# GRU recurrence: three-word hidden-state layout, state update folded into one scan, chunk-wise state split and reordered vector work

A Trainium2 kernel in raw Bass, reviewed for correctness before it was run.

## The reference

~~~python
import numpy as np
import jax
import jax.numpy as jnp
def _softmax(x, axis=-1):
    return jax.nn.softmax(x, axis=axis)
def _gelu(x):
    return jax.nn.gelu(x, approximate=True)
def _silu(x):
    return jax.nn.silu(x)
def _sigmoid(x):
    return jax.nn.sigmoid(x)
def _layernorm(x, axis=-1, eps=1e-05):
    m = jnp.mean(x, axis=axis, keepdims=True)
    v = jnp.var(x, axis=axis, keepdims=True)
    return (x - m) / jnp.sqrt(v + eps)
def _scatter_add(tgt, idx, src, axis=0):
    return tgt.at[idx].add(src)
def _segment_sum(src, seg, n):
    return jax.ops.segment_sum(src, seg, n)
kernel_name = 'mk_cond_resid_d2_seqx_r4_0b37c4'
def setup_inputs(seed: int=0):
    np.random.seed(seed)
    _w = jnp.asarray
    def _rec_inputs():
        import jax
        import jax.numpy as jnp
        _rk = jax.random.key(seed)
        x = -0.000125 + 0.9999 * jax.random.normal(jax.random.fold_in(_rk, 1), (8, 256, 256), jnp.float32)
        _lenS = 256 - jax.random.randint(jax.random.fold_in(_rk, 7), (8,), 0, max(1, 256 // 4) + 1, jnp.int32)
        _lenS2 = 256 - jax.random.randint(jax.random.fold_in(_rk, 8), (8,), 0, max(1, 256 // 4) + 1, jnp.int32)
        cond_1024 = 0.00513981 + 1.0024 * jax.random.normal(jax.random.fold_in(_rk, 11), (8, 256), jnp.float32)
        return (x, cond_1024)
    x, cond_1024 = _rec_inputs()
    def _L0_cond_setup():
        import jax, jax.numpy as jnp
        import numpy as np
        IN_FEATURES = 256
        OUT_FEATURES = 256
        BATCH = 32
        SEQ = 256
        EPS = 1e-08
        key = jax.random.key(seed)
        k1, k2, k3 = jax.random.split(key, 3)
        Efou = jax.random.normal(k1, (BATCH, SEQ, IN_FEATURES), dtype=jnp.float32)
        y = jax.random.normal(k2, (BATCH, IN_FEATURES), dtype=jnp.float32)
        weight = jax.random.normal(k3, (IN_FEATURES, OUT_FEATURES), dtype=jnp.float32)
        return {'Efou': Efou, 'y': y, 'weight': weight}
    _L0_cond_all = _L0_cond_setup()
    _L0_cond_in = {k: v for k, v in _L0_cond_all.items() if k in ('weight',)}
    del _L0_cond_all
    def _L1_cond_setup():
        import jax, jax.numpy as jnp
        import numpy as np
        B, T, C = (64, 128, 256)
        key = jax.random.key(seed)
        ks = jax.random.split(key, 17)
        s_in = 1.0 / np.sqrt(C)
        def lin(kw, kb, fan_in):
            s = 1.0 / np.sqrt(fan_in)
            W = jax.random.uniform(kw, (C, fan_in), jnp.float32, -s, s)
            b = jax.random.uniform(kb, (C,), jnp.float32, -s, s)
            return (W, b)
        Wxz, bxz = lin(ks[0], ks[1], C)
        Whz, bhz = lin(ks[2], ks[3], C)
        Wxr, bxr = lin(ks[4], ks[5], C)
        Whr, bhr = lin(ks[6], ks[7], C)
        Wxh, bxh = lin(ks[8], ks[9], C)
        Whh, bhh = lin(ks[10], ks[11], C)
        Whq, bhq = lin(ks[12], ks[13], C)
        X = jax.random.normal(ks[14], (B, T, C), jnp.float32)
        h0 = jax.random.normal(ks[15], (B, C), jnp.float32)
        return {'X': X, 'h0': h0, 'Wxz': Wxz, 'bxz': bxz, 'Whz': Whz, 'bhz': bhz, 'Wxr': Wxr, 'bxr': bxr, 'Whr': Whr, 'bhr': bhr, 'Wxh': Wxh, 'bxh': bxh, 'Whh': Whh, 'bhh': bhh, 'Whq': Whq, 'bhq': bhq}
    _L1_cond_all = _L1_cond_setup()
    _L1_cond_in = {k: v for k, v in _L1_cond_all.items() if k in ('Wxz', 'bxz', 'Whz', 'bhz', 'Wxr', 'bxr', 'Whr', 'bhr', 'Wxh', 'bxh', 'Whh', 'bhh', 'Whq', 'bhq')}
    del _L1_cond_all
    return {'x': x, 'cond_1024': cond_1024, 'L0_cond_weight': _L0_cond_in['weight'], 'L1_cond_Wxz': _L1_cond_in['Wxz'], 'L1_cond_bxz': _L1_cond_in['bxz'], 'L1_cond_Whz': _L1_cond_in['Whz'], 'L1_cond_bhz': _L1_cond_in['bhz'], 'L1_cond_Wxr': _L1_cond_in['Wxr'], 'L1_cond_bxr': _L1_cond_in['bxr'], 'L1_cond_Whr': _L1_cond_in['Whr'], 'L1_cond_bhr': _L1_cond_in['bhr'], 'L1_cond_Wxh': _L1_cond_in['Wxh'], 'L1_cond_bxh': _L1_cond_in['bxh'], 'L1_cond_Whh': _L1_cond_in['Whh'], 'L1_cond_bhh': _L1_cond_in['bhh'], 'L1_cond_Whq': _L1_cond_in['Whq'], 'L1_cond_bhq': _L1_cond_in['bhq']}
def reference(x, cond_1024, L0_cond_weight, L1_cond_Wxz, L1_cond_bxz, L1_cond_Whz, L1_cond_bhz, L1_cond_Wxr, L1_cond_bxr, L1_cond_Whr, L1_cond_bhr, L1_cond_Wxh, L1_cond_bxh, L1_cond_Whh, L1_cond_bhh, L1_cond_Whq, L1_cond_bhq):
    import jax
    import jax.numpy as jnp
    def _L0_cond_ref(Efou, y, weight):
        import jax, jax.numpy as jnp
        import numpy as np
        IN_FEATURES = 256
        OUT_FEATURES = 256
        BATCH = 32
        SEQ = 256
        EPS = 1e-08
        scale = 1.0 / np.sqrt(np.float32(weight.shape[0]))
        ys = y * scale
        d = jax.lax.rsqrt(jnp.einsum('bi,io->bo', ys * ys, weight * weight) + EPS)
        out = jnp.einsum('bsi,io->bso', Efou * ys[:, None, :], weight) * d[:, None, :]
        return out
    def _L1_cond_ref(X, h0, Wxz, bxz, Whz, bhz, Wxr, bxr, Whr, bhr, Wxh, bxh, Whh, bhh, Whq, bhq):
        import jax, jax.numpy as jnp
        import numpy as np
        B, T, C = (64, 128, 256)
        Xz = jnp.einsum('btc,hc->tbh', X, Wxz) + bxz
        Xr = jnp.einsum('btc,hc->tbh', X, Wxr) + bxr
        Xh = jnp.einsum('btc,hc->tbh', X, Wxh) + bxh
        def step(H, xs):
            xz, xr, xh = xs
            Z = jax.nn.sigmoid(xz + H @ Whz.T + bhz)
            R = jax.nn.sigmoid(xr + H @ Whr.T + bhr)
            H_tilda = jnp.tanh(xh + R * H @ Whh.T + bhh)
            H_new = Z * H + (1.0 - Z) * H_tilda
            Y = H_new @ Whq.T + bhq
            return (H_new, Y)
        _, Ys = jax.lax.scan(step, h0, (Xz, Xr, Xh))
        return jnp.transpose(Ys, (1, 0, 2))
    x = x + _L0_cond_ref(x, cond_1024, L0_cond_weight)
    x = x + _L1_cond_ref(x, cond_1024, L1_cond_Wxz, L1_cond_bxz, L1_cond_Whz, L1_cond_bhz, L1_cond_Wxr, L1_cond_bxr, L1_cond_Whr, L1_cond_bhr, L1_cond_Wxh, L1_cond_bxh, L1_cond_Whh, L1_cond_bhh, L1_cond_Whq, L1_cond_bhq)
    return x
_drawn_inputs = setup_inputs
def setup_inputs(seed=0):
    import zlib
    import numpy as np
    out = dict(_drawn_inputs(seed))
    spreads = {}
    factors = {'L1_cond_bxz': 25.497,
     'L1_cond_Whz': 3.857,
     'L1_cond_bhz': 27.414,
     'L1_cond_Wxr': 21.502,
     'L1_cond_bxr': 64.0,
     'L1_cond_Whr': 50.116,
     'L1_cond_bhr': 64.0,
     'L1_cond_bxh': 5.111,
     'L1_cond_bhh': 5.653}
    for name, (base, spread) in spreads.items():
        noise = np.random.default_rng([zlib.crc32(name.encode()), seed]).standard_normal(out[name].shape)
        drawn = base * np.exp(spread * noise) if base else spread * noise
        out[name] = jnp.asarray(drawn.astype(out[name].dtype))
    for name, factor in factors.items():
        out[name] = (out[name] * factor).astype(out[name].dtype)
    return out
~~~

## The kernel before

This version passed the check below.

~~~python
import concourse.bass as bass
from concourse import mybir
from contextlib import ExitStack
def modulated_linear_then_gru(
    nc: bass.Bass,
    x_cm: bass.AP,
    cond_cm: bass.AP,
    w_mod_cm: bass.AP,
    w_in_cm: bass.AP,
    w_rec_cm: bass.AP,
    w_out_cm: bass.AP,
    gate_bias: bass.AP,
    out_bias: bass.AP,
    out: bass.AP,
):
    fp32 = mybir.dt.float32
    bf16 = mybir.dt.bfloat16
    ALU = mybir.AluOpType
    ACT = mybir.ActivationFunctionType
    P = 128
    KC = x_cm.shape[1]
    C = P * KC
    B = cond_cm.shape[2]
    T = x_cm.shape[2] // B
    BLOCK = 16
    BC = BLOCK * B
    BODY = 2 * BLOCK
    ITERS = T // BODY
    NB = T // BLOCK
    GROUPS = 4
    GC = T * B // GROUPS
    PARTS = 3
    R, Z, G = 0, 1, 2
    EPS = 1e-8
    SCALE = float(C) ** -0.5
    ctx = ExitStack()
    with ctx:
        def sb(name, shape, dt=fp32):
            return ctx.enter_context(nc.sbuf_tensor(name, shape, dt))
        def pb(name):
            return ctx.enter_context(nc.psum_tensor(name, [P, 512], fp32))
        def sem(name):
            return ctx.enter_context(nc.semaphore(name))
        x = sb("x", [P, KC, T * B])
        x1 = sb("x1", [P, KC, (1 + NB + 1) * BC])
        cond = sb("cond", [P, KC, B])
        w_mod = sb("w_mod", [P, KC, C])
        w_in = sb("w_in", [P, 3, KC, C])
        w_rec = sb("w_rec", [P, 3, KC, C])
        w_rest = sb("w_rest", [P, 3, KC, C])
        w_part = [sb(f"w_part{i}", [P, 3, KC, C], bf16) for i in range(PARTS)]
        w_out = sb("w_out", [P, KC, C])
        bq = sb("bq", [P, KC])
        bias = sb("bias", [96, 3, C])
        bias_hi = sb("bias_hi", [96, 3, C], bf16)
        bias_rest = sb("bias_rest", [96, 3, C])
        bias_mid = sb("bias_mid", [96, 3, C], bf16)
        bias_rest2 = sb("bias_rest2", [96, 3, C])
        bias_parts = sb("bias_parts", [96, 3, C], bf16)
        ones = sb("ones", [96, BC], bf16)
        ys = sb("ys", [P, KC, B])
        ys_sq = sb("ys_sq", [P, KC, B])
        w_mod_sq = sb("w_mod_sq", [P, KC, C])
        d_sq = sb("d_sq", [P, KC, B])
        minus_half = sb("minus_half", [P, KC, B])
        d = sb("d", [P, KC, B])
        xs = sb("xs", [P, KC, T, B])
        lin = sb("lin", [P, KC, T, B])
        hidden = sb("hidden", [P, KC, BODY, PARTS, B, 2])
        r_hidden = sb("r_hidden", [P, KC, PARTS, B])
        r_gate = sb("r_gate", [P, KC, B])
        z_sum = sb("z_sum", [P, KC, B])
        z_pre = sb("z_pre", [P, KC, B])
        z_gate = sb("z_gate", [P, KC, B])
        scan_mul = sb("scan_mul", [P, KC, B, 2])
        scan_add = sb("scan_add", [P, KC, B, 2])
        result = sb("result", [P, 2, KC, BC])
        hidden_bf = hidden[:, :, :, :, :, :].rearrange("p k s g b two -> p k s (g b two)").bitcast(bf16)
        r_hidden_bf = r_hidden[:, :, :, :].rearrange("p k g b -> p k (g b)").bitcast(bf16)
        def h_parts(k, slot, lo, hi):
            return hidden_bf[:, k, slot, 4 * B * lo + 3:4 * B * hi:4]
        def rh_parts(k, lo, hi):
            return r_hidden_bf[:, k, 2 * B * lo + 1:2 * B * hi:2]
        chunk_bank = [[pb(f"chunk_bank{p}{k}") for k in range(KC)] for p in range(2)]
        z_bank = [pb(f"z_bank{p}") for p in range(2)]
        z_rec_bank = pb("z_rec_bank")
        y_bank = pb("y_bank")
        lin_bank = [chunk_bank[1], [z_bank[1], y_bank]]
        def pre(parity, gate, m, lo, hi):
            if gate == Z:
                return z_bank[parity][:, m * BC + lo * B:m * BC + hi * B]
            at = 0 if gate == R else BC
            return chunk_bank[parity][m][:, at + lo * B:at + hi * B]
        ld_cond, ld_wmod, ld_bias, ld_bq = sem("ld_cond"), sem("ld_wmod"), sem("ld_bias"), sem("ld_bq")
        ld_x = [sem(f"ld_x{i}") for i in range(GROUPS)]
        ld_win, ld_wrec, ld_wout = sem("ld_win"), sem("ld_wrec"), sem("ld_wout")
        dve_step = sem("dve_step")
        ys_ready = sem("ys_ready")
        wsq_ready = sem("wsq_ready")
        dsq_ready = sem("dsq_ready")
        d_sq_ready = sem("d_sq_ready")
        exponent_ready = sem("exponent_ready")
        d_ready = sem("d_ready")
        bias_ready = sem("bias_ready")
        part_ready = sem("part_ready")
        rest_ready = sem("rest_ready")
        xs_ready = sem("xs_ready")
        linp_ready = sem("linp_ready")
        lin_ready = sem("lin_ready")
        x1_ready = sem("x1_ready")
        y_ready = sem("y_ready")
        res_ready = sem("res_ready")
        stored = [sem(f"stored{q}") for q in range(2)]
        pre_r = [sem(f"pre_r{k}") for k in range(KC)]
        rec_z = sem("rec_z")
        pre_g = [sem(f"pre_g{k}") for k in range(KC)]
        r_ready = [sem(f"r_ready{k}") for k in range(KC)]
        z_ready = sem("z_ready")
        g_ready = [sem(f"g_ready{k}") for k in range(KC)]
        rh_ready = [sem(f"rh_ready{k}") for k in range(KC)]
        rh_rest = sem("rh_rest")
        rh_rest2 = sem("rh_rest2")
        z_summed = sem("z_summed")
        pre_z = sem("pre_z")
        gates_ready = sem("gates_ready")
        h_ready = [sem(f"h_ready{k}") for k in range(KC)]
        h_rest = sem("h_rest")
        h_rest2 = sem("h_rest2")
        block = ctx.enter_context(nc.Block())
        @block.sync
        def _(sp):
            sp.dma_start(cond[:, :, :], cond_cm).then_inc(ld_cond, 16)
            for q in range(2):
                sp.sem_inc(stored[q], 16)
            sp.dma_start(x[:, :, 0:GC], x_cm[:, :, 0:GC]).then_inc(ld_x[0], 16)
            sp.dma_start(w_rec[:, :, :, :], w_rec_cm).then_inc(ld_wrec, 16)
            for i in range(1, GROUPS):
                at = slice(i * GC, (i + 1) * GC)
                sp.dma_start(x[:, :, at], x_cm[:, :, at]).then_inc(ld_x[i], 16)
            sp.dma_start(w_out[:, :, :], w_out_cm).then_inc(ld_wout, 16)
            def store(n, parity):
                sp.wait_ge(res_ready, (n + 1) * KC)
                sp.dma_start(out[:, :, bass.ds(n * BC, BC)], result[:, 1 - parity, :, :]
                             ).then_inc(stored[1 - parity], 16)
            with sp.Fori(0, ITERS) as it:
                for p in range(2):
                    store(it * 2 + p, p)
            store(NB, 0)
            sp.wait_ge(stored[0], 16 + 16 * ITERS)
            sp.wait_ge(stored[1], 16 + 16 * (ITERS + 1))
        @block.gpsimd
        def _(pool):
            nc.gpsimd.memset(minus_half[:, :, :], -0.5).then_inc(exponent_ready, 1)
            nc.gpsimd.memset(x1[:, :, 0:BC], 0.0)
            nc.gpsimd.memset(x1[:, :, (1 + NB) * BC:], 0.0).then_inc(x1_ready, 1)
            pool.wait_ge(exponent_ready, 1)
            pool.wait_ge(d_sq_ready, 1)
            nc.gpsimd.tensor_tensor(d[:, :, :], d_sq[:, :, :], minus_half[:, :, :], ALU.pow).then_inc(d_ready, 1)
            for i in range(GROUPS):
                pool.wait_ge(lin_ready, i + 1)
                for k in range(KC):
                    add = nc.gpsimd.tensor_tensor(
                        x1[:, k, BC + i * GC:BC + (i + 1) * GC],
                        lin[:, k, :, :].rearrange("p t b -> p (t b)")[:, i * GC:(i + 1) * GC],
                        x[:, k, i * GC:(i + 1) * GC], ALU.add)
                add.then_inc(x1_ready, 1)
        @block.scalar
        def _(act):
            act.dma_start(w_mod[:, :, :], w_mod_cm).then_inc(ld_wmod, 16)
            act.dma_start(bias[:, :, :], gate_bias).then_inc(ld_bias, 16)
            act.dma_start(w_in[:, :, :, :], w_in_cm).then_inc(ld_win, 16)
            act.dma_start(bq[:, :], out_bias).then_inc(ld_bq, 16)
            act.wait_ge(ld_wrec, 16)
            nc.scalar.activation(w_part[0][:, :, :, :], w_rec[:, :, :, :], ACT.Copy).then_inc(part_ready, 1)
            act.wait_ge(rest_ready, 1)
            nc.scalar.activation(w_part[1][:, :, :, :], w_rest[:, :, :, :], ACT.Copy).then_inc(part_ready, 1)
            with act.Fori(0, ITERS) as it:
                for s in range(BODY):
                    t = it * BODY + s
                    p, j = s // BLOCK, s % BLOCK
                    for k in range(KC):
                        act.wait_ge(pre_r[k], t + 1)
                        nc.scalar.activation(r_gate[:, k, :], pre(p, R, k, j, j + 1),
                                             ACT.Sigmoid).then_inc(r_ready[k], 1)
                    act.wait_ge(pre_z, t + 1)
                    nc.scalar.activation(z_gate[:, :, :], z_pre[:, :, :], ACT.Sigmoid).then_inc(z_ready, 1)
                    for k in range(KC):
                        act.wait_ge(pre_g[k], t + 1)
                        nc.scalar.activation(scan_add[:, k, :, 0], pre(p, G, k, j, j + 1),
                                             ACT.Tanh).then_inc(g_ready[k], 1)
        @block.vector
        def _(dve):
            done = [0]
            def own(ins):
                done[0] += 1
                ins.then_inc(dve_step, 1)
                dve.wait_ge(dve_step, done[0])
            def h_word(slot, part, k=slice(0, KC)):
                return hidden[:, k, slot, part, :, 1]
            def split_h(slot, t1):
                for k in range(KC):
                    dve.wait_ge(h_ready[k], t1)
                nc.vector.tensor_tensor(h_word(slot, 1), h_word(slot, 0), h_high(slot, 0), ALU.subtract
                                        ).then_inc(h_rest, 1)
                dve.wait_ge(h_rest, t1)
                nc.vector.tensor_tensor(h_word(slot, 2), h_word(slot, 1), h_high(slot, 1), ALU.subtract
                                        ).then_inc(h_rest2, 1)
            def h_high(slot, part):
                return hidden_bf[:, :, slot, 4 * B * part + 3:4 * B * (part + 1):4]
            dve.wait_ge(ld_cond, 16)
            own(nc.vector.tensor_scalar(ys[:, :, :], cond[:, :, :], SCALE, None, ALU.mult))
            nc.vector.tensor_tensor(ys_sq[:, :, :], ys[:, :, :], ys[:, :, :], ALU.mult).then_inc(ys_ready, 1)
            dve.wait_ge(ld_wmod, 16)
            nc.vector.tensor_tensor(w_mod_sq[:, :, :], w_mod[:, :, :], w_mod[:, :, :], ALU.mult).then_inc(wsq_ready, 1)
            def scale_x(i):
                dve.wait_ge(ld_x[i], 16)
                steps = slice(i * T // GROUPS, (i + 1) * T // GROUPS)
                for k in range(KC):
                    mul = nc.vector.tensor_tensor(
                        xs[:, k, steps, :], x[:, k, i * GC:(i + 1) * GC].rearrange("p (t b) -> p t b", b=B),
                        ys[:, k, :].unsqueeze(1).to_broadcast([P, T // GROUPS, B]), ALU.mult)
                mul.then_inc(xs_ready, 1)
            def modulate(i):
                dve.wait_ge(linp_ready, i + 1)
                steps = slice(i * T // GROUPS, (i + 1) * T // GROUPS)
                for k in range(KC):
                    mul = nc.vector.tensor_tensor(
                        lin[:, k, steps, :], lin_bank[i % 2][k][:, :].rearrange("p (t b) -> p t b", b=B),
                        d[:, k, :].unsqueeze(1).to_broadcast([P, T // GROUPS, B]), ALU.mult)
                mul.then_inc(lin_ready, 1)
            scale_x(0)
            own(nc.vector.memset(hidden[:, :, :, :, :, :], 0.0))
            for k in range(KC):
                nc.vector.tensor_copy(h_word(BODY - 1, 0, k), cond[:, k, :]).then_inc(h_ready[k], 1)
            dve.wait_ge(dsq_ready, 1)
            nc.vector.tensor_scalar(d_sq[:, :, :], z_rec_bank[:, 0:KC * B].rearrange("p (k b) -> p k b", k=KC),
                                    EPS, None, ALU.add).then_inc(d_sq_ready, 1)
            split_h(BODY - 1, 1)
            nc.vector.memset(scan_mul[:, :, :, :], 0.0)
            own(nc.vector.memset(ones[:, :], 1.0))
            for i in range(1, GROUPS):
                scale_x(i)
                if i == 1:
                    dve.wait_ge(d_ready, 1)
                modulate(i - 1)
                if i == 1:
                    dve.wait_ge(ld_bias, 16)
                    own(nc.vector.tensor_copy(bias_hi[:, :, :], bias[:, :, :]))
                    own(nc.vector.tensor_tensor(bias_rest[:, :, :], bias[:, :, :], bias_hi[:, :, :], ALU.subtract))
                    own(nc.vector.tensor_copy(bias_mid[:, :, :], bias_rest[:, :, :]))
                    own(nc.vector.tensor_tensor(bias_rest2[:, :, :], bias_rest[:, :, :], bias_mid[:, :, :],
                                                ALU.subtract))
                    nc.vector.tensor_copy(bias_parts[0:32, :, :], bias_hi[0:32, :, :])
                    nc.vector.tensor_copy(bias_parts[32:64, :, :], bias_mid[32:64, :, :])
                    nc.vector.tensor_copy(bias_parts[64:96, :, :], bias_rest2[64:96, :, :]).then_inc(bias_ready, 1)
                if i == 2:
                    dve.wait_ge(part_ready, 1)
                    nc.vector.tensor_tensor(w_rest[:, :, :, :], w_rec[:, :, :, :], w_part[0][:, :, :, :],
                                            ALU.subtract).then_inc(rest_ready, 1)
            modulate(GROUPS - 1)
            dve.wait_ge(part_ready, 2)
            nc.vector.tensor_tensor(w_part[2][:, :, :, :], w_rest[:, :, :, :], w_part[1][:, :, :, :],
                                    ALU.subtract).then_inc(rest_ready, 1)
            dve.wait_ge(ld_bq, 16)
            def finish(it, n, parity, k):
                if k == 0:
                    dve.wait_ge(stored[1 - parity], it * 16 + 16)
                nc.vector.scalar_tensor_tensor(
                    out=result[:, 1 - parity, k, :], in0=y_bank[:, k * BC:(k + 1) * BC], scalar=bq[:, k:k + 1],
                    in1=x1[:, k, bass.ds(n * BC, BC)], op0=ALU.add, op1=ALU.add).then_inc(res_ready, 1)
            with dve.Fori(0, ITERS) as it:
                for s in range(BODY):
                    t = it * BODY + s
                    p, j = s // BLOCK, s % BLOCK
                    n = it * 2 + p
                    before = (s - 1) % BODY
                    for k in range(KC):
                        dve.wait_ge(r_ready[k], t + 1)
                        nc.vector.tensor_tensor(r_hidden[:, k, 0, :], r_gate[:, k, :], h_word(before, 0, k),
                                                ALU.mult).then_inc(rh_ready[k], 1)
                    dve.wait_ge(rh_ready[1], t + 1)
                    nc.vector.tensor_tensor(r_hidden[:, :, 1, :], r_hidden[:, :, 0, :],
                                            r_hidden_bf[:, :, 1:2 * B:2], ALU.subtract).then_inc(rh_rest, 1)
                    dve.wait_ge(rh_rest, t + 1)
                    nc.vector.tensor_tensor(r_hidden[:, :, 2, :], r_hidden[:, :, 1, :],
                                            r_hidden_bf[:, :, 2 * B + 1:4 * B:2], ALU.subtract).then_inc(rh_rest2, 1)
                    dve.wait_ge(rec_z, t + 1)
                    nc.vector.tensor_reduce(
                        z_sum[:, :, :],
                        z_rec_bank[:, 0:KC * PARTS * B].rearrange("p (m g b) -> p m b g", m=KC, g=PARTS),
                        axis=mybir.AxisListType.X, op=ALU.add).then_inc(z_summed, 1)
                    dve.wait_ge(z_summed, t + 1)
                    nc.vector.tensor_tensor(
                        z_pre[:, :, :], z_sum[:, :, :],
                        z_bank[p][:, 0:KC * BC].rearrange("p (m c) -> p m c", m=KC)[:, :, j * B:(j + 1) * B],
                        ALU.add).then_inc(pre_z, 1)
                    if j in (8, 9):
                        if j == 8:
                            dve.wait_ge(y_ready, n + 1)
                        finish(it, n, p, j - 8)
                    dve.wait_ge(z_ready, t + 1)
                    nc.vector.tensor_tensor(scan_add[:, :, :, 1], z_gate[:, :, :], h_word(before, 0),
                                            ALU.mult)
                    nc.vector.tensor_scalar(scan_mul[:, :, :, 1], z_gate[:, :, :], -1.0, 1.0, ALU.mult,
                                            ALU.add).then_inc(gates_ready, 1)
                    dve.wait_ge(gates_ready, t + 1)
                    for k in range(KC):
                        dve.wait_ge(g_ready[k], t + 1)
                        nc.vector.tensor_tensor_scan(
                            hidden[:, k, s, 0, :, :].rearrange("p b two -> p (b two)"),
                            scan_mul[:, k, :, :].rearrange("p b two -> p (b two)"),
                            scan_add[:, k, :, :].rearrange("p b two -> p (b two)"),
                            0.0, ALU.mult, ALU.add).then_inc(h_ready[k], 1)
                    split_h(s, t + 2)
            dve.wait_ge(y_ready, NB + 1)
            for k in range(KC):
                finish(ITERS, NB, 0, k)
        @block.tensor
        def _(pe):
            def product(cols, w, m, moving, first):
                for k in range(KC):
                    mm = nc.tensor.matmul(cols, w[:, k, m * P:(m + 1) * P], moving(k),
                                          start=(first and k == 0), stop=True, skip_group_check=True)
                return mm
            def in_tile(n, parity, gate, m, k):
                first = k == 0 and (gate == R or (gate == Z and m == 0))
                return nc.tensor.matmul(pre(parity, gate, m, 0, BLOCK), w_in[:, gate, k, m * P:(m + 1) * P],
                                        x1[:, k, bass.ds((n + 1) * BC, BC)],
                                        start=first, stop=True, skip_group_check=True)
            def in_bias(parity, gate, m):
                return nc.tensor.matmul(pre(parity, gate, m, 0, BLOCK), bias_parts[:, gate, m * P:(m + 1) * P],
                                        ones[:, :], start=False, stop=True, skip_group_check=True)
            def out_tile(parity, m, k):
                return nc.tensor.matmul(y_bank[:, m * BC:(m + 1) * BC], w_out[:, k, m * P:(m + 1) * P],
                                        hidden[:, k, parity * BLOCK:(parity + 1) * BLOCK, 0, :, 1],
                                        start=(m == 0 and k == 0), stop=True, skip_group_check=True)
            def rec(cols, gate, m, k, wp, moving, first=False):
                return nc.tensor.matmul(cols, w_part[wp][:, gate, k, m * P:(m + 1) * P], moving,
                                        start=first, stop=True, skip_group_check=True)
            pe.wait_ge(ys_ready, 1)
            pe.wait_ge(wsq_ready, 1)
            for m in range(KC):
                mm = product(z_rec_bank[:, m * B:(m + 1) * B], w_mod_sq, m, lambda k: ys_sq[:, k, :], m == 0)
            mm.then_inc(dsq_ready, 1)
            pe.wait_ge(ld_wmod, 16)
            for i in range(GROUPS):
                pe.wait_ge(xs_ready, i + 1)
                if i >= 2:
                    pe.wait_ge(lin_ready, i - 1)
                for m in range(KC):
                    mm = product(lin_bank[i % 2][m][:, :], w_mod, m,
                                 lambda k: xs[:, k, i * T // GROUPS:(i + 1) * T // GROUPS, :]
                                 .rearrange("p t b -> p (t b)"), True)
                mm.then_inc(linp_ready, 1)
                if i == 1:
                    pe.wait_ge(ld_win, 16)
                    pe.wait_ge(bias_ready, 1)
                    pe.wait_ge(x1_ready, 2)
                    for gate in (R, Z, G):
                        for m in range(KC):
                            for k in range(KC):
                                in_tile(0, 0, gate, m, k)
                            in_bias(0, gate, m)
            pe.wait_ge(lin_ready, GROUPS)
            pe.wait_ge(x1_ready, 1 + GROUPS)
            pe.wait_ge(part_ready, 2)
            pe.wait_ge(rest_ready, 2)
            pe.wait_ge(ld_wout, 16)
            OUT_AT = {1: (0, 0), 2: (0, 1), 3: (1, 0), 4: (1, 1)}
            IN_AT = {j: c for j, c in zip((0, 5, 6, 7, 8, 9, 10, 11, 12, 13, 14, 15),
                                          [(g, m, k) for g in (R, Z, G) for m in range(KC) for k in range(KC)])}
            FIRST_PART = ((0, 0), (1, 0), (0, 1), (1, 1))
            with pe.Fori(0, ITERS) as it:
                for s in range(BODY):
                    t = it * BODY + s
                    p, j = s // BLOCK, s % BLOCK
                    n = it * 2 + p
                    before = (s - 1) % BODY
                    for k, m in FIRST_PART:
                        if m == 0:
                            pe.wait_ge(h_ready[k], t + 1)
                        for wp in range(PARTS):
                            rec(pre(p, R, m, j, j + 1), R, m, k, wp, h_parts(k, before, 0, 1))
                    pe.wait_ge(h_rest, t + 1)
                    for m in range(KC):
                        for k in range(KC):
                            for wp in range(2):
                                rec(pre(p, R, m, j, j + 1), R, m, k, wp, h_parts(k, before, 1, 2))
                    pe.wait_ge(h_rest2, t + 1)
                    for m in range(KC):
                        for k in range(KC):
                            mm = rec(pre(p, R, m, j, j + 1), R, m, k, 0, h_parts(k, before, 2, 3))
                        mm.then_inc(pre_r[m], 1)
                    for m in range(KC):
                        for k in range(KC):
                            for wp in range(3):
                                mm = rec(z_rec_bank[:, m * PARTS * B:(m + 1) * PARTS * B], Z, m, k, wp,
                                         h_parts(k, before, 0, PARTS), m == 0 and k == 0 and wp == 0)
                    mm.then_inc(rec_z, 1)
                    for k, m in FIRST_PART:
                        if m == 0:
                            pe.wait_ge(rh_ready[k], t + 1)
                        for wp in range(PARTS):
                            rec(pre(p, G, m, j, j + 1), G, m, k, wp, rh_parts(k, 0, 1))
                    pe.wait_ge(rh_rest, t + 1)
                    for m in range(KC):
                        for k in range(KC):
                            for wp in range(2):
                                rec(pre(p, G, m, j, j + 1), G, m, k, wp, rh_parts(k, 1, 2))
                    pe.wait_ge(rh_rest2, t + 1)
                    for m in range(KC):
                        for k in range(KC):
                            mm = rec(pre(p, G, m, j, j + 1), G, m, k, 0, rh_parts(k, 2, 3))
                        mm.then_inc(pre_g[m], 1)
                    if j in OUT_AT:
                        m, k = OUT_AT[j]
                        if m == 0 and k == 0 and p == 1:
                            pe.wait_ge(res_ready, n * KC)
                        mm = out_tile(1 - p, m, k)
                        if m == KC - 1 and k == KC - 1:
                            mm.then_inc(y_ready, 1)
                    if j in IN_AT:
                        gate, m, k = IN_AT[j]
                        in_tile(n + 1, 1 - p, gate, m, k)
                        if k == KC - 1:
                            in_bias(1 - p, gate, m)
            for k in range(KC):
                pe.wait_ge(h_ready[k], T + 1)
            pe.wait_ge(res_ready, KC * NB)
            for m in range(KC):
                for k in range(KC):
                    mm = out_tile(1, m, k)
            mm.then_inc(y_ready, 1)
def kernel(**inputs):
    import numpy as np
    import concourse.bacc as bacc
    from concourse.bass_utils import run_bass_kernel_spmd
    def channel_major(a):
        return np.ascontiguousarray(np.asarray(a).T.reshape(-1, 128, a.shape[0]).transpose(1, 0, 2))
    x = np.asarray(inputs["x"])
    nb, nt, nch = x.shape
    w = {g: (inputs[f"L1_cond_Wx{g}"], inputs[f"L1_cond_Wh{g}"]) for g in "rzh"}
    bias = np.zeros((96, 3, nch), x.dtype)
    for i, g in enumerate("rzh"):
        for row in (0, 32, 64):
            bias[row, i] = inputs[f"L1_cond_bx{g}"]
            bias[row + 1, i] = inputs[f"L1_cond_bh{g}"]
    arrays = {
        "x_cm": channel_major(x.transpose(1, 0, 2).reshape(nt * nb, nch)),
        "cond_cm": channel_major(inputs["cond_1024"]),
        "w_mod_cm": channel_major(np.asarray(inputs["L0_cond_weight"]).T),
        "w_in_cm": np.ascontiguousarray(np.stack([channel_major(w[g][0]) for g in "rzh"], 1)),
        "w_rec_cm": np.ascontiguousarray(np.stack([channel_major(w[g][1]) for g in "rzh"], 1)),
        "w_out_cm": channel_major(inputs["L1_cond_Whq"]),
        "gate_bias": bias,
        "out_bias": np.ascontiguousarray(np.asarray(inputs["L1_cond_bhq"]).reshape(-1, 128).T),
    }
    nc = bacc.Bacc("TRN2", target_bir_lowering=False, num_devices=1)
    args = [nc.dram_tensor(k, a.shape, mybir.dt.from_np(a.dtype), kind="ExternalInput").ap() for k, a in arrays.items()]
    out = nc.dram_tensor("out_cm", (128, nch // 128, (nt + 16) * nb), mybir.dt.from_np(x.dtype), kind="ExternalOutput").ap()
    modulated_linear_then_gru(nc, *args, out)
    got = run_bass_kernel_spmd(nc, [arrays], core_ids=[0]).results[0]["out_cm"]
    return np.ascontiguousarray(got[:, :, 16 * nb:].reshape(128, nch // 128, nt, nb).transpose(3, 2, 1, 0).reshape(nb, nt, nch))
~~~

## The change

The change shortens the serial path of each GRU step. The update Z*h + (1-Z)*G becomes one scan per chunk that computes h, then G-h, then h + (1-Z)*(G-h). ScalarE writes sigmoid(-z) straight into the scan multipliers and tanh straight into the previous hidden slot, so the two VectorE gate instructions disappear. The first residual of the hidden state is split and signalled per chunk so TensorE can start earlier, and the z reduction moves ahead of the last r*h residual.

~~~diff
--- before.py
+++ after.py
@@ -65,21 +65,23 @@
         minus_half = sb("minus_half", [P, KC, B])
         d = sb("d", [P, KC, B])
         xs = sb("xs", [P, KC, T, B])
         lin = sb("lin", [P, KC, T, B])
-        hidden = sb("hidden", [P, KC, BODY, PARTS, B, 2])
+        PART = 3 * B
+        hidden = sb("hidden", [P, KC, BODY, PARTS * PART])
         r_hidden = sb("r_hidden", [P, KC, PARTS, B])
         r_gate = sb("r_gate", [P, KC, B])
         z_sum = sb("z_sum", [P, KC, B])
         z_pre = sb("z_pre", [P, KC, B])
-        z_gate = sb("z_gate", [P, KC, B])
-        scan_mul = sb("scan_mul", [P, KC, B, 2])
-        scan_add = sb("scan_add", [P, KC, B, 2])
+        scan_mul = sb("scan_mul", [P, KC, PART])
         result = sb("result", [P, 2, KC, BC])
-        hidden_bf = hidden[:, :, :, :, :, :].rearrange("p k s g b two -> p k s (g b two)").bitcast(bf16)
+        hidden_bf = hidden[:, :, :, :].bitcast(bf16)
         r_hidden_bf = r_hidden[:, :, :, :].rearrange("p k g b -> p k (g b)").bitcast(bf16)
+        every_chunk = slice(0, KC)
+        def h_word(k, slot, part=0):
+            return hidden[:, k, slot, PART * part + 2:PART * (part + 1):3]
         def h_parts(k, slot, lo, hi):
-            return hidden_bf[:, k, slot, 4 * B * lo + 3:4 * B * hi:4]
+            return hidden_bf[:, k, slot, 2 * PART * lo + 5:2 * PART * hi:6]
         def rh_parts(k, lo, hi):
             return r_hidden_bf[:, k, 2 * B * lo + 1:2 * B * hi:2]
         chunk_bank = [[pb(f"chunk_bank{p}{k}") for k in range(KC)] for p in range(2)]
         z_bank = [pb(f"z_bank{p}") for p in range(2)]
@@ -114,18 +116,18 @@
         pre_r = [sem(f"pre_r{k}") for k in range(KC)]
         rec_z = sem("rec_z")
         pre_g = [sem(f"pre_g{k}") for k in range(KC)]
         r_ready = [sem(f"r_ready{k}") for k in range(KC)]
-        z_ready = sem("z_ready")
+        y_gate_ready = sem("y_gate_ready")
         g_ready = [sem(f"g_ready{k}") for k in range(KC)]
         rh_ready = [sem(f"rh_ready{k}") for k in range(KC)]
         rh_rest = sem("rh_rest")
         rh_rest2 = sem("rh_rest2")
         z_summed = sem("z_summed")
         pre_z = sem("pre_z")
-        gates_ready = sem("gates_ready")
+        h_copied = sem("h_copied")
         h_ready = [sem(f"h_ready{k}") for k in range(KC)]
-        h_rest = sem("h_rest")
+        h_rest = [sem(f"h_rest{k}") for k in range(KC)]
         h_rest2 = sem("h_rest2")
         block = ctx.enter_context(nc.Block())
         @block.sync
         def _(sp):
@@ -182,32 +184,30 @@
                         act.wait_ge(pre_r[k], t + 1)
                         nc.scalar.activation(r_gate[:, k, :], pre(p, R, k, j, j + 1),
                                              ACT.Sigmoid).then_inc(r_ready[k], 1)
                     act.wait_ge(pre_z, t + 1)
-                    nc.scalar.activation(z_gate[:, :, :], z_pre[:, :, :], ACT.Sigmoid).then_inc(z_ready, 1)
+                    nc.scalar.activation(scan_mul[:, :, 2::3], z_pre[:, :, :], ACT.Sigmoid,
+                                         scale=-1.0).then_inc(y_gate_ready, 1)
                     for k in range(KC):
                         act.wait_ge(pre_g[k], t + 1)
-                        nc.scalar.activation(scan_add[:, k, :, 0], pre(p, G, k, j, j + 1),
+                        nc.scalar.activation(hidden[:, k, (s - 1) % BODY, 3:3 + PART:3], pre(p, G, k, j, j + 1),
                                              ACT.Tanh).then_inc(g_ready[k], 1)
         @block.vector
         def _(dve):
             done = [0]
             def own(ins):
                 done[0] += 1
                 ins.then_inc(dve_step, 1)
                 dve.wait_ge(dve_step, done[0])
-            def h_word(slot, part, k=slice(0, KC)):
-                return hidden[:, k, slot, part, :, 1]
             def split_h(slot, t1):
                 for k in range(KC):
                     dve.wait_ge(h_ready[k], t1)
-                nc.vector.tensor_tensor(h_word(slot, 1), h_word(slot, 0), h_high(slot, 0), ALU.subtract
-                                        ).then_inc(h_rest, 1)
-                dve.wait_ge(h_rest, t1)
-                nc.vector.tensor_tensor(h_word(slot, 2), h_word(slot, 1), h_high(slot, 1), ALU.subtract
-                                        ).then_inc(h_rest2, 1)
-            def h_high(slot, part):
-                return hidden_bf[:, :, slot, 4 * B * part + 3:4 * B * (part + 1):4]
+                    nc.vector.tensor_tensor(h_word(k, slot, 1), h_word(k, slot), h_parts(k, slot, 0, 1), ALU.subtract
+                                            ).then_inc(h_rest[k], 1)
+                dve.wait_ge(h_rest[1], t1)
+                nc.vector.tensor_tensor(h_word(every_chunk, slot, 2), h_word(every_chunk, slot, 1),
+                                        h_parts(every_chunk, slot, 1, 2), ALU.subtract).then_inc(h_rest2, 1)
+                nc.vector.tensor_copy(hidden[:, :, slot, 4:4 + PART:3], h_word(every_chunk, slot)).then_inc(h_copied, 1)
             dve.wait_ge(ld_cond, 16)
             own(nc.vector.tensor_scalar(ys[:, :, :], cond[:, :, :], SCALE, None, ALU.mult))
             nc.vector.tensor_tensor(ys_sq[:, :, :], ys[:, :, :], ys[:, :, :], ALU.mult).then_inc(ys_ready, 1)
             dve.wait_ge(ld_wmod, 16)
@@ -228,16 +228,17 @@
                         lin[:, k, steps, :], lin_bank[i % 2][k][:, :].rearrange("p (t b) -> p t b", b=B),
                         d[:, k, :].unsqueeze(1).to_broadcast([P, T // GROUPS, B]), ALU.mult)
                 mul.then_inc(lin_ready, 1)
             scale_x(0)
-            own(nc.vector.memset(hidden[:, :, :, :, :, :], 0.0))
+            own(nc.vector.memset(hidden[:, :, :, :], 0.0))
             for k in range(KC):
-                nc.vector.tensor_copy(h_word(BODY - 1, 0, k), cond[:, k, :]).then_inc(h_ready[k], 1)
+                nc.vector.tensor_copy(h_word(k, BODY - 1), cond[:, k, :]).then_inc(h_ready[k], 1)
             dve.wait_ge(dsq_ready, 1)
             nc.vector.tensor_scalar(d_sq[:, :, :], z_rec_bank[:, 0:KC * B].rearrange("p (k b) -> p k b", k=KC),
                                     EPS, None, ALU.add).then_inc(d_sq_ready, 1)
             split_h(BODY - 1, 1)
-            nc.vector.memset(scan_mul[:, :, :, :], 0.0)
+            own(nc.vector.memset(scan_mul[:, :, :], 0.0))
+            own(nc.vector.memset(scan_mul[:, :, 1::3], -1.0))
             own(nc.vector.memset(ones[:, :], 1.0))
             for i in range(1, GROUPS):
                 scale_x(i)
                 if i == 1:
@@ -275,21 +276,21 @@
                     n = it * 2 + p
                     before = (s - 1) % BODY
                     for k in range(KC):
                         dve.wait_ge(r_ready[k], t + 1)
-                        nc.vector.tensor_tensor(r_hidden[:, k, 0, :], r_gate[:, k, :], h_word(before, 0, k),
+                        nc.vector.tensor_tensor(r_hidden[:, k, 0, :], r_gate[:, k, :], h_word(k, before),
                                                 ALU.mult).then_inc(rh_ready[k], 1)
                     dve.wait_ge(rh_ready[1], t + 1)
                     nc.vector.tensor_tensor(r_hidden[:, :, 1, :], r_hidden[:, :, 0, :],
                                             r_hidden_bf[:, :, 1:2 * B:2], ALU.subtract).then_inc(rh_rest, 1)
-                    dve.wait_ge(rh_rest, t + 1)
-                    nc.vector.tensor_tensor(r_hidden[:, :, 2, :], r_hidden[:, :, 1, :],
-                                            r_hidden_bf[:, :, 2 * B + 1:4 * B:2], ALU.subtract).then_inc(rh_rest2, 1)
                     dve.wait_ge(rec_z, t + 1)
                     nc.vector.tensor_reduce(
                         z_sum[:, :, :],
                         z_rec_bank[:, 0:KC * PARTS * B].rearrange("p (m g b) -> p m b g", m=KC, g=PARTS),
                         axis=mybir.AxisListType.X, op=ALU.add).then_inc(z_summed, 1)
+                    dve.wait_ge(rh_rest, t + 1)
+                    nc.vector.tensor_tensor(r_hidden[:, :, 2, :], r_hidden[:, :, 1, :],
+                                            r_hidden_bf[:, :, 2 * B + 1:4 * B:2], ALU.subtract).then_inc(rh_rest2, 1)
                     dve.wait_ge(z_summed, t + 1)
                     nc.vector.tensor_tensor(
                         z_pre[:, :, :], z_sum[:, :, :],
                         z_bank[p][:, 0:KC * BC].rearrange("p (m c) -> p m c", m=KC)[:, :, j * B:(j + 1) * B],
@@ -297,21 +298,15 @@
                     if j in (8, 9):
                         if j == 8:
                             dve.wait_ge(y_ready, n + 1)
                         finish(it, n, p, j - 8)
-                    dve.wait_ge(z_ready, t + 1)
-                    nc.vector.tensor_tensor(scan_add[:, :, :, 1], z_gate[:, :, :], h_word(before, 0),
-                                            ALU.mult)
-                    nc.vector.tensor_scalar(scan_mul[:, :, :, 1], z_gate[:, :, :], -1.0, 1.0, ALU.mult,
-                                            ALU.add).then_inc(gates_ready, 1)
-                    dve.wait_ge(gates_ready, t + 1)
+                    dve.wait_ge(h_copied, t + 1)
+                    dve.wait_ge(y_gate_ready, t + 1)
                     for k in range(KC):
                         dve.wait_ge(g_ready[k], t + 1)
-                        nc.vector.tensor_tensor_scan(
-                            hidden[:, k, s, 0, :, :].rearrange("p b two -> p (b two)"),
-                            scan_mul[:, k, :, :].rearrange("p b two -> p (b two)"),
-                            scan_add[:, k, :, :].rearrange("p b two -> p (b two)"),
-                            0.0, ALU.mult, ALU.add).then_inc(h_ready[k], 1)
+                        nc.vector.tensor_tensor_scan(hidden[:, k, s, 0:PART], scan_mul[:, k, :],
+                                                     hidden[:, k, before, 2:2 + PART], 0.0, ALU.mult, ALU.add
+                                                     ).then_inc(h_ready[k], 1)
                     split_h(s, t + 2)
             dve.wait_ge(y_ready, NB + 1)
             for k in range(KC):
                 finish(ITERS, NB, 0, k)
@@ -331,9 +326,9 @@
                 return nc.tensor.matmul(pre(parity, gate, m, 0, BLOCK), bias_parts[:, gate, m * P:(m + 1) * P],
                                         ones[:, :], start=False, stop=True, skip_group_check=True)
             def out_tile(parity, m, k):
                 return nc.tensor.matmul(y_bank[:, m * BC:(m + 1) * BC], w_out[:, k, m * P:(m + 1) * P],
-                                        hidden[:, k, parity * BLOCK:(parity + 1) * BLOCK, 0, :, 1],
+                                        h_word(k, slice(parity * BLOCK, (parity + 1) * BLOCK)),
                                         start=(m == 0 and k == 0), stop=True, skip_group_check=True)
             def rec(cols, gate, m, k, wp, moving, first=False):
                 return nc.tensor.matmul(cols, w_part[wp][:, gate, k, m * P:(m + 1) * P], moving,
                                         start=first, stop=True, skip_group_check=True)
@@ -380,11 +375,11 @@
                         if m == 0:
                             pe.wait_ge(h_ready[k], t + 1)
                         for wp in range(PARTS):
                             rec(pre(p, R, m, j, j + 1), R, m, k, wp, h_parts(k, before, 0, 1))
-                    pe.wait_ge(h_rest, t + 1)
-                    for m in range(KC):
-                        for k in range(KC):
+                    for k in range(KC):
+                        pe.wait_ge(h_rest[k], t + 1)
+                        for m in range(KC):
                             for wp in range(2):
                                 rec(pre(p, R, m, j, j + 1), R, m, k, wp, h_parts(k, before, 1, 2))
                     pe.wait_ge(h_rest2, t + 1)
                     for m in range(KC):
~~~

## The check

The check is the build for the chip, then a run in the instruction-level simulator with its race detector on. The run must end, and the outputs must be finite and agree with the reference within bounds. The ways it can end:

A. it passes
B. a data race: two accesses to the same memory (SBUF, PSUM or DRAM) that nothing orders, a PSUM bank conflict among them
C. a semaphore race: a wait that different increments can meet, or an increment or clear that is not ordered with a wait and can change what the wait sees
D. deadlock or hang: instructions wait on each other for ever, whether the build finds the cycle, the simulator stops, or the run times out
E. NaN or inf turns up in an output or on the way
F. wrong values: finite, but they differ from the reference by more than the check allows
G. a read of memory that was never written or still holds another tile's data, or an access out of bounds
H. the build refuses the kernel: no space, an operand or instruction that the hardware rules do not allow, or a check of the builder such as low-precision accumulation
I. the chip stops the program with an error

## The review, before the run

Sizes used here: B=8, KC=2, BODY=32, T=256, PART=24, so one hidden slot has 72 words.

**Layout.**
- `h_word` takes words 2,5,…,23 of its part.
- `h_parts(k, slot, 0, 1)` takes bf16 elements 5,11,…,47, the high halves of those words.
- With `lo=0, hi=3` the stride stays 6 and gives 24 columns in (part, batch) order, which the `"p (m g b)"` reduction expects.
- Tanh goes to `3:3 + PART:3`, words 3…24. The copy of h goes to `4:4 + PART:3`, words 4…25.
- Words 24 and 25 lie in part 1's span, but part 1 uses only 26,29,…,47, so nothing collides.

**Scan arithmetic.** `in1` is words 2..25: h, G, h for each batch element. The multipliers are 0, -1, 1-Z. The state becomes h, then G-h, then (1-Z)(G-h)+h, which equals Z*h+(1-Z)*G. The result lands on word 2+3b, where `h_word` reads it. The leading 0 multiplies a finite state. `scale=-1.0` gives 1-Z directly.

**Initialisation.** `hidden` is cleared whole. `scan_mul` is zeroed and then set to -1 at `1::3`, both under `own`. ScalarE fills `2::3` before the first scan. No unwritten word is read.

**`hidden`, slot `before`.**
- Scan t-1 writes words 0..23, and ScalarE later overwrites 3,6,…. The order is h_ready → TensorE → `pre_g` → tanh.
- The h copy precedes the next r*h work on VectorE, so it is also ordered before tanh.
- Scan t waits on `h_copied`, `y_gate_ready` and `g_ready[k]`.
- Scan output is slot s and its input is slot s-1, so there is no in-place overlap.

**Interleaved accesses that nothing orders.** The copy into words 4,7,… can run while TensorE reads word 2,5,… high halves. After the loop it can run beside the final `out_tile`. The addresses are disjoint. The earlier kernel already had ScalarE and VectorE writing alternate words of `scan_add` unordered, and that passed, so strided accesses are evidently compared exactly. This place deserves the least trust.

**Slot reuse.** `out_tile` for the previous block runs at j=1..4, and VectorE waits on `y_ready` at j=8. A slot is rewritten only in the block after that.

**`split_h`.** The second residual waits only on `h_rest[1]` but reads both chunks. VectorE finishes in order, and the earlier kernel relied on the same thing with `rh_ready[1]`. The copy follows waits on both `h_ready` semaphores.

**`scan_mul` and `z_pre`.** ScalarE writes `scan_mul` after `pre_z` at t+1, which VectorE issues after scan t-1 has been waited for. `z_pre` is rewritten only after the previous `y_gate_ready` wait.

**Counts.** The prologue gives 1 each to `h_ready[k]`, `h_rest[k]`, `h_rest2` and `h_copied`, and each step adds 1. Step t waits for t+1, and `split_h(s, t + 2)` matches the new values. `y_gate_ready` rises once per step. Each has one producer engine, so no wait can be met by a different increment.

**Deadlock.** The reduction now precedes `rh_rest2`. It waits on `rec_z`, which TensorE raises before any wait on r*h, so there is no cycle. ScalarE's r, z, g order still agrees with the producers.

**PSUM.** The R residual loop now runs k outside m, but every R product still precedes `pre_r[m]`. A G write to `chunk_bank[p][0]` waits for `rh_ready[0]`, after ScalarE's read of it. `z_rec_bank` is rewritten only after the next `h_ready`. No start flag changed.

**Build.** `hidden` grows from 12288 to 18432 bytes per partition. The total is near 135 KB, against the roughly 208 KiB usable that the Trainium skill's SBUF page gives. Operands start element-aligned and need few dimensions. No removed name is still used.

**Numerics.** The new form adds one fp32 rounding in G-h, about 1e-7. The three-part bf16 products are unchanged apart from summation order. The recurrence looks contracting, by an estimate of its gains, so this should not grow.

Chances: A 0.90, B 0.04, C 0.01, D 0.01, E 0.005, F 0.02, G 0.005, H 0.008, I 0.002.

Forecast: A

## The result

The version passed the check.

## Which parts matter

Each of these was run through the same check:

- the change without its part at lines 198 to 209 (from `def h_word(slot, part, k=slice(0, KC)):`) of the kernel before: was refused by the build ("IndexError: too many indices for AP: access pattern is 4-dimensional, but 6 were indexed /   line 459, in kernel: modulated_linear_then_gru(nc, *args, out) /   line 194, in modulated_linear_then_gru: @block.vector")

## Why

**The run.** The version passed the build, the race detector and the comparison. No run isolates any single ordering, so the reasons below come from the code. Every "slip" is not run.

**The folded scan.** `in1` is `hidden[:, k, before, 2:2 + PART]`, words 2 to 25 with B = 8 and `PART = 3 * B` = 24. Per batch element it reads h, G, h against multipliers 0, -1, 1-Z.
- The state goes h, G-h, (1-Z)(G-h)+h, which equals Z*h+(1-Z)*G. It lands on words 2, 5, …, 23, where `h_word` reads it.
- The zero multiplier cuts the carry between batch elements as long as the state is finite.
- Slip: swapping the starts 3 and 4 of the tanh and copy destinations would give h, 0, G. The new state would be G, finite and wrong.
- Slip: leaving out `scale=-1.0` would put Z where 1-Z belongs and exchange the weights of h and G.

**The overhang.** Tanh writes up to word 24 and the copy up to word 25, both inside part 1's span. Part 1 itself uses words 26, 29, …, 47, because `h_word` starts at `PART * part + 2`. The overhang therefore touches no residual.

**Tanh over the old scan output.** Scan t-1 wrote words 3, 6, …, 21, which ScalarE then overwrites. The chain is `h_ready[k]`, TensorE's `pe.wait_ge(h_ready[k], t + 1)`, its products, then `act.wait_ge(pre_g[k], t + 1)`. Scan t reads those words only after `dve.wait_ge(g_ready[k], t + 1)`.

**Accesses with no order.** The copy into words 4, 7, …, 25 can run beside TensorE's reads of words 2, 5, …, 23. The bytes are disjoint and the detector accepted them. The earlier kernel had the same kind of interleaving in `scan_add` and passed.

**The multipliers.** ScalarE rewrites `scan_mul[:, :, 2::3]` after `pre_z`. VectorE raises that only after `split_h` has waited for both `h_ready` values of the previous scans. The two overlapping memsets are separated by `own`.

**The moved reduction.** On VectorE, `dve.wait_ge(rec_z, t + 1)` now stands before the subtract that raises `rh_rest2`. On TensorE, the z products and `mm.then_inc(rec_z, 1)` stand before every wait on r*h of the same step. TensorE can raise `rec_z` without VectorE's later work, so no cycle forms. Slip: z products placed after `pe.wait_ge(rh_rest2, t + 1)` would leave each engine waiting for the other.

**Counts.** The prologue raises `h_ready[k]`, `h_rest[k]`, `h_rest2` and `h_copied` to 1, and each step adds 1. Step t waits for t + 1, and `split_h(s, t + 2)` follows.

**The run with a part left out.** Keeping the old helpers in `@block.vector` was refused with "IndexError: too many indices for AP: access pattern is 4-dimensional, but 6 were indexed". The old `h_word` has six indices and `hidden` is now 4-dimensional. This shows that the helpers and the layout must change together. It says nothing about ordering or values.

**Not settled.** No run shows whether `dve.wait_ge(h_copied, t + 1)` is needed beyond the VectorE waits that follow the copy, how much error margin is left, or what the change gains in time.

## On a chip

The Trainium skill's activation-table page says that ScalarE evaluates fitted piecewise cubics; nothing shown compares sigmoid and tanh errors on silicon, carried through 256 steps, with those in the simulator. Same-engine reads after writes also matter, because the skill's VectorE page reports stale reads on trn2 between consecutive instructions without a semaphore. In the code, `split_h` reads both chunks after waiting only on `h_rest[1]`, which relies on the earlier chunk-0 instruction having completed too.

## The review in hindsight

The forecast was right. The deciding step was writing the scan out as h, G-h, (1-Z)(G-h)+h over words 2 to 25, with the destination words of tanh, copy and residuals listed, so that layout and arithmetic were checked together. The review also found an unordered pair on interleaved words, the copy beside TensorE's reads. It closed it with disjoint addresses and the precedent of `scan_add` in a version that had passed.

One real gap is in the numerics: "The recurrence looks contracting, by an estimate of its gains" gives no numbers. The inputs scale `L1_cond_Whr` by 50.116 and `L1_cond_Whz` by 3.857, so the estimate deserved to be shown. The pass shows that the result stayed within bounds for the inputs that were run, not that the recurrence contracts.

## What to carry to other kernels

When several update instructions are folded into one scan over interleaved words, list word by word who writes each position, and evaluate the recurrence for one group with real multipliers. Check the words that run past one part into the span of the next. When a wait moves earlier on one engine, confirm that the engine that raises the semaphore does so before any wait on work that the move delayed. A layout change has to take every indexing helper with it; here an old helper left in place was refused at build.
